# A change to a kernel

A Trainium2 kernel in raw Bass. Each change is traced through the code before it is run; then its result is given, and at the end why.

## The inputs

From the reference program:

~~~python
kernel_name = 'mk_xattn_ffn_d2_seqx_r8_2cc2ec'
~~~

The reference program's inputs, by name, type and shape:

~~~text
x: float32 [8, 256, 128]
ctx_768: float32 [8, 256, 96]
L0_xattn_Wq: float32 [128, 1024]
L0_xattn_Wk: float32 [96, 1024]
L0_xattn_Wv: float32 [96, 1024]
L0_xattn_Wo: float32 [1024, 128]
L0_xattn_bo: float32 [128]
L0_ffn_Wg: float32 [8, 128]
L0_ffn_W1: float32 [8, 512, 128]
L0_ffn_b1: float32 [8, 512]
L0_ffn_Wo: float32 [128, 256]
L0_ffn_bo: float32 [128]
L1_xattn_q_w: float32 [128, 128]
L1_xattn_q_b: float32 [128]
L1_xattn_k_w: float32 [96, 128]
L1_xattn_k_b: float32 [128]
L1_xattn_v_w: float32 [96, 128]
L1_xattn_v_b: float32 [128]
L1_xattn_ln_g: float32 [128]
L1_xattn_ln_b: float32 [128]
L1_xattn_tln_g: float32 [96]
L1_xattn_tln_b: float32 [96]
L1_ffn_clip_x: float32 [1]
L1_ffn_clip_down: float32 [1]
L1_ffn_w_gate: float32 [352, 128]
L1_ffn_w_up: float32 [352, 128]
L1_ffn_w_down: float32 [128, 352]
~~~

## The kernel

This version passes the check below. Parts that the changes do not touch are left out, as marked.

~~~python
from contextlib import ExitStack
import concourse.bass as bass
from concourse import mybir
F32 = mybir.dt.float32
F16 = mybir.dt.float16
BF16 = mybir.dt.bfloat16
ALU = mybir.AluOpType
ACT = mybir.ActivationFunctionType
AX = mybir.AxisListType
P = 128
B = 8
S = 256
QT = S // P
NT = B * QT
N = B * S
D = 128
C = 96
H0 = 16
DH0 = 64
E = 8
# ... lines 21 to 39 left out
def cross_ffn_network(nc, x, ctx_tok, ctx_t, l0_wq_t, l0_wk_t, l0_wv, l0_wo, l0_bo, f0_wg, f0_w1, f0_b1,
                      f0_wo_t, f0_bo, l1_qw, l1_qb, l1_kw, l1_kb, l1_vw, l1_vb, l1_g, l1_b, l1_tg, l1_tb,
                      f1_cx, f1_cd, f1_wg, f1_wu, f1_wd, out, stop=99, dump=None):
    with ExitStack() as ctx:
        def sb(name, shape, dt=F32):
            return ctx.enter_context(nc.sbuf_tensor(name, shape, dt))
        def sem(name):
            return ctx.enter_context(nc.semaphore(name))
        banks = [ctx.enter_context(nc.psum_tensor(f"bank{i}", [P, 512], F32)) for i in range(8)]
        height = [min(P, FF - P * i) for i in range(FT)]
        xres = sb("xres", [P, NT, D])
        ident = sb("ident", [P, P])
        ctx_halves = sb("ctx_halves", [P, 2 * N], F16)
        ctx_hi, ctx_lo = ctx_halves[:, 0:N], ctx_halves[:, N:2 * N]
        zt_halves = sb("zt_halves", [P, 2 * N], F16)
        zt_hi, zt_lo = zt_halves[:, 0:N], zt_halves[:, N:2 * N]
# ... lines 56 to 60 left out
        mv = sb("mv", [P, NT, 2])
        var_eps = sb("var_eps", [P, NT])
        rstd = sb("rstd", [P, NT])
        minus_half = sb("minus_half", [P, NT])
# ... lines 65 to 74 left out
        arena_v = sb("arena_v", [P, NT * H0 * (2 * DH0 + 1)], F16)
        arena_o = sb("arena_o", [P, NT * H0 * DH0])
        v_hi = arena_v[:, 0:NT * H0 * (DH0 + 1)].rearrange("p (t h d) -> p t h d", t=NT, h=H0)
        v_lo = arena_v[:, NT * H0 * (DH0 + 1):].rearrange("p (t h d) -> p t h d", t=NT, h=H0)
        o_all = arena_o[:, :].rearrange("p (t h d) -> p t h d", t=NT, h=H0)
        at = 0
        def temp(width):
            nonlocal at
            at += width
            return arena_o[:, at - width:at]
        wq_t = temp(H0 * P).rearrange("p (h d) -> p h d", h=H0)
        wk_t = temp(H0 * P).rearrange("p (h c) -> p h c", h=H0)
        ctx_raw = temp(N)
        wv_raw = temp(H0 * DH0)
        z0 = temp(NT * D).rearrange("p (t d) -> p t d", t=NT)
# ... lines 90 to 96 stand in the diff
        p0_mm, p0_hi, p0_lo = sem("p0_mm"), sem("p0_hi"), sem("p0_lo")
        NM = H0 // 4
        NV = NT * 2
        Z_AT = NM + NV
        HH = H0 // 2
# ... lines 102 to 125 stand in the diff
                                        ALU.add)
# ... lines 127 to 133 stand in the diff
                    act.wait_ge(p0_mm, n + 1)
                    nc.scalar.activation(m_hi[:, 4 * n:4 * n + 4, :],
                                         banks[n % 8][:, :].rearrange("p (h c) -> p h c", h=4)[:, :, 0:C],
                                         ACT.Copy).then_inc(p0_hi, 1)
                def value_halves(k):
                    for j in range(8):
                        act.wait_ge(p0_mm, k * 8 + (NM + j + 1))
                        nc.scalar.activation(v_hi[:, k * 4 + j // 2, HH * (j % 2):HH * (j % 2) + HH, 0:DH0],
                                             banks[(NM + j) % 8][:, :].rearrange("p (h d) -> p h d", h=HH),
                                             ACT.Copy).then_inc(p0_hi, 1)
                with act.Fori(0, NV // 8) as k:
                    value_halves(k)
                for n in range(NT // 4):
                    act.wait_ge(p0_mm, Z_AT + n + 1)
                    nc.scalar.activation(zt_hi[:, 512 * n:512 * n + 512], banks[(Z_AT + n) % 8][:, :],
                                         ACT.Copy).then_inc(p0_hi, 1)
# ... lines 150 to 159 stand in the diff
                for t in range(NT):
                    dve.wait_ge(st0, t + 1)
# ... lines 162 to 177 stand in the diff
                                            banks[n % 8][:, :].rearrange("p (h c) -> p h c", h=4)[:, :, 0:C],
                                            m_hi[:, 4 * n:4 * n + 4, :], ALU.subtract).then_inc(p0_lo, 1)
                with dve.Fori(0, NV // 8) as k:
                    for j in range(8):
                        heads = slice(HH * (j % 2), HH * (j % 2) + HH)
                        dve.wait_ge(p0_hi, k * 8 + (NM + j + 1))
                        nc.vector.tensor_tensor(v_lo[:, k * 4 + j // 2, heads, :],
                                                banks[(NM + j) % 8][:, :].rearrange("p (h d) -> p h d", h=HH),
                                                v_hi[:, k * 4 + j // 2, heads, 0:DH0],
                                                ALU.subtract).then_inc(p0_lo, 1)
                for n in range(NT // 4):
                    dve.wait_ge(p0_hi, Z_AT + n + 1)
                    nc.vector.tensor_tensor(zt_lo[:, 512 * n:512 * n + 512], banks[(Z_AT + n) % 8][:, :],
                                            zt_hi[:, 512 * n:512 * n + 512], ALU.subtract).then_inc(p0_lo, 1)
            @block.tensor
# ... lines 193 to 205 stand in the diff
                        wait(pe, p0_lo, k * 8 + (NM + j - 7))
                        tokens = bass.ds(k * 512 + (j // 2) * P, P)
                        heads = slice(512 * (j % 2), 512 * (j % 2) + 512)
                        bank = banks[(NM + j) % 8]
                        nc.tensor.matmul(bank[:, :], ctx_hi[0:C, tokens], wv_hi[0:C, heads], start=True, stop=False)
                        nc.tensor.matmul(bank[:, :], ctx_lo[0:C, tokens], wv_hi[0:C, heads], start=False, stop=False)
                        nc.tensor.matmul(bank[:, :], ctx_hi[0:C, tokens], wv_lo[0:C, heads], start=False,
                                         stop=True).then_inc(p0_mm, 1)
# ... lines 214 to 221 stand in the diff
                        last = nc.tensor.transpose(banks[(Z_AT + n) % 8][:, P * j:P * j + P], z0[:, 4 * n + j, :],
                                                   ident[:, :])
                    last.then_inc(p0_mm, 1)
        scratch = ExitStack()
        def sb1(name, shape, dt=F32):
            return scratch.enter_context(nc.sbuf_tensor(name, shape, dt))
        RING = 4
        t_hi = sb1("t_hi", [P, H0, S], F16)
        t_lo = sb1("t_lo", [P, H0, S], F16)
        p32 = sb1("p32", [P, 2, QT * S])
        p_hi = sb1("p_hi", [P, RING, QT * S], F16)
        p_lo = sb1("p_lo", [P, RING, QT * S], F16)
# ... lines 234 to 240 left out
        SCALE0 = DH0 ** -0.5
        t_done, t_hi_ready, t_lo_ready, max_done, max_read = (
            sem(n) for n in ("t_done", "t_hi_ready", "t_lo_ready", "max_done", "max_read"))
        shift_in_psum, shift_read, scores_done, p32_ready, lo_ready, pv_done, sum_inverted, o_read = (
            sem(n) for n in ("shift_in_psum", "shift_read", "scores_done", "p32_ready", "lo_ready",
                             "pv_done", "sum_inverted", "o_read"))
        shift_row = [sem("shift_row_even"), sem("shift_row_odd")]
# ... lines 248 to 259 left out
        with nc.Block() as block:
            @block.tensor
            def _(pe):
# ... lines 263 to 271 left out
                def maxima(b, s):
# ... lines 273 to 275 left out
                    for q in range(QT):
                        last = nc.tensor.matmul(max_bank[s % 2][:, S * q:S * q + S],
                                                t_hi[0:C, s % H0, P * q:P * q + P], ctx_hi[0:C, keys],
                                                start=True, stop=True)
                    last.then_inc(max_done, 1)
                def shift(b, s):
                    pe.wait_ge(max_read, count(b, s) + 4)
                    wait(pe, shift_read, b * 4 + s // 4)
                    nc.tensor.transpose(o_bank[0][0:4 * QT, SHIFT_AT:SHIFT_AT + P], neg_max[:, (s // 4) % 2, :],
                                        ident[:, :]).then_inc(shift_in_psum, 1)
                def scores(b, s):
# ... lines 287 to 292 left out
                    for k in range(QT):
                        dst = score_bank[s % 2][:, S * k:S * k + S]
                        keys = bass.ds((b + s // H0) * S + P * k, P)
                        nc.tensor.matmul(dst, ctx_hi[0:C + 1, keys], t_hi[0:C + 1, h, :], start=True, stop=False)
                        nc.tensor.matmul(dst, ctx_hi[0:C, keys], t_lo[0:C, h, :], start=False, stop=False)
                        last = nc.tensor.matmul(dst, ctx_lo[0:C, keys], t_hi[0:C, h, :], start=False, stop=True)
                    last.then_inc(scores_done, 1)
                def values(b, s):
# ... lines 301 to 304 left out
                    for q in range(QT):
                        c0 = (DH0 + 1) * (2 * q + left)
                        dst = o_bank[(s // 2) % 2][:, c0:c0 + DH0 + 1]
                        for k in range(QT):
                            tile = b * QT + (s // H0 * QT + k)
                            w = slice(S * k + P * q, S * k + P * q + P)
                            nc.tensor.matmul(dst, p_hi[:, r, w], v_hi[:, tile, h, :], start=(k == 0), stop=False)
                            nc.tensor.matmul(dst[:, 0:DH0], p_hi[:, r, w], v_lo[:, tile, h, :], start=False, stop=False)
                            last = nc.tensor.matmul(dst, p_lo[:, r, w], v_hi[:, tile, h, :], start=False,
                                                    stop=(k == QT - 1))
                    last.then_inc(pv_done, 1)
                def step(b, s):
                    if not isinstance(b, int):
# ... lines 318 to 322 left out
                        work_out(pe, counts, [v[:, t, u % H0, :] for t in tiles for v in (v_hi, v_lo)])
# ... lines 324 to 335 left out
            def _(act):
# ... lines 337 to 343 left out
                def t_halves(b, s):
# ... lines 345 to 347 left out
                    nc.scalar.activation(t_hi[0:C, h:h + 2, :],
                                         t_bank[(s // 2) % 2][0:C, :].rearrange("p (h q) -> p h q", h=2),
                                         ACT.Copy).then_inc(t_hi_ready, 1)
# ... lines 351 to 357 left out
            def _(pool):
                def step(b, s):
                    if there(b, s):
# ... lines 361 to 363 left out
                        nc.gpsimd.tensor_tensor(p_lo[:, r, :], p32[:, s % 2, :], p_hi[:, r, :],
                                                ALU.subtract).then_inc(lo_ready, 1)
                steps(pool, step)
            @block.vector
            def _(dve):
                def t_rest(b, s):
# ... lines 370 to 372 left out
                    nc.vector.tensor_tensor(t_lo[0:C, h:h + 2, :],
                                            t_bank[(s // 2) % 2][0:C, :].rearrange("p (h q) -> p h q", h=2),
                                            t_hi[0:C, h:h + 2, :], ALU.subtract).then_inc(t_lo_ready, 1)
# ... lines 376 to 390 left out
                def output(b, s):
# ... lines 392 to 395 left out
                    nc.vector.reciprocal(rsum[:, g, :, :], o[:, :, :, DH0]).then_inc(sum_inverted, 1)
                    dve.wait_ge(sum_inverted, pair + 1)
                    nc.vector.tensor_tensor(o_all[:, bass.ds((b + s // H0) * QT, QT), h:h + 2, :], o[:, :, :, 0:DH0],
                                            rsum[:, g, :, :].unsqueeze(3).to_broadcast([P, QT, 2, DH0]),
                                            ALU.mult).then_inc(o_read, 1)
# ... lines 401 to 422 left out
        if stop == 1:
            done = sem("done")
# ... lines 425 to 432 left out
        at = 0
# ... lines 434 to 477 left out
        ld4, ld4c, ldw6 = sem("ld4"), sem("ld4c"), sem("ldw6")
        rows_zero, rows_ones, zc_ones, rows_filled, gains_in = (
            sem(n) for n in ("rows_zero", "rows_ones", "zc_ones", "rows_filled", "gains_in"))
        stc, mvc, vec, rsc, zc_ready, bias_done, bias_read, zct_done, zct_read, v1_done, v1_read = (
            sem(n) for n in ("stc", "mvc", "vec", "rsc", "zc_ready", "bias_done", "bias_read", "zct_done", "zct_read",
# ... lines 483 to 495 left out
        earlier = sb1("earlier", [P, E, E])
# ... lines 497 to 501 left out
        ld_w1, ld_wg, ld_b1, ld_f0 = sem("ld_w1"), sem("ld_wg"), sem("ld_b1"), sem("ld_f0")
        o_t_done, o_t_read, y1_done, x1_ready = (
            sem(n) for n in ("o_t_done", "o_t_read", "y1_done", "x1_ready"))
        st1, mv1, ve1, rs1, z1_ready, z1t_done, z1_hi_ready, z1_lo_ready = (
            sem(n) for n in ("st1", "mv1", "ve1", "rs1", "z1_ready", "z1t_done", "z1_hi_ready", "z1_lo_ready"))
        wg_shifted, wgt_done, wgt_hi_ready, wgt_lo_ready, gates_done = (
            sem(n) for n in ("wg_shifted", "wgt_done", "wgt_hi_ready", "wgt_lo_ready", "gates_done"))
        w1_shifted, w1_bias, w1t_done, w1t_hi_ready, w1t_lo_ready = (
            sem(n) for n in ("w1_shifted", "w1_bias", "w1t_done", "w1t_hi_ready", "w1t_lo_ready"))
        masks_set, route, prob_ready, logits_read, logits_shifted, weights_scaled = (
            sem(n) for n in ("masks_set", "route", "prob_ready", "logits_read", "logits_shifted", "weights_scaled"))
# ... lines 513 to 518 left out
        with nc.Block() as block:
# ... lines 520 to 539 left out
            def _(pe):
                for i in range(LAST):
# ... lines 542 to 548 left out
                    if i == LAG_PROJECT:
                        pe.wait_ge(wg_shifted, 2)
                        nc.tensor.transpose(z_bank[:, 0:E], wg_shift[:, :], ident[0:E, 0:E]).then_inc(wgt_done, 1)
# ... lines 552 to 568 left out
                    if 0 <= t < NT:
# ... lines 570 to 572 left out
                        nc.tensor.transpose(z_bank[:, 0:P], z1[:, t % 2, :], ident[:, :]).then_inc(z1t_done, 1)
# ... lines 574 to 624 left out
            def _(act):
                for i in range(LAST):
                    t = i
                    if t < NT:
                        act.wait_ge(o_t_done, t + 1)
                        wait(act, y1_done, t - 1)
                        for half, bank in enumerate((o_front, o_back)):
                            nc.scalar.activation(o_t[:, t % 2, 4 * half:4 * half + 4, :],
                                                 bank[:, :].rearrange("p (c q) -> p c q", c=4), ACT.Copy).then_inc(o_t_read, 1)
# ... lines 634 to 638 left out
                    if i == BIAS_AT + 1:
                        act.wait_ge(bias_done, 1)
                        nc.scalar.activation(q_arr[:, :, :].rearrange("p g r -> p (g r)"), side_bank[1][:, :],
                                             ACT.Copy).then_inc(bias_read, 1)
                    if i == BIAS_AT + 2:
                        act.wait_ge(bias_done, 2)
                        nc.scalar.activation(v_arr[C:C + 1, :], side_bank[1][C:C + 1, 0:D], ACT.Copy).then_inc(bias_read, 1)
                    if i == BIAS_AT + 3:
                        act.wait_ge(bias_done, 3)
                        nc.scalar.activation(k_arr[C:C + 1, :, :].rearrange("p g r -> p (g r)"),
                                             side_bank[1][C:C + 1, :], ACT.Copy).then_inc(bias_read, 1)
                    if 0 <= i - 1 - ZC_AT < NT // 4:
                        n = i - 1 - ZC_AT
                        act.wait_ge(zct_done, n + 1)
                        nc.scalar.activation(zc_t[0:C, 512 * n:512 * n + 512], side_bank[1][0:C, :],
                                             ACT.Copy).then_inc(zct_read, 1)
                    if 0 <= i - 1 - V_AT < NT // 4:
                        n = i - 1 - V_AT
                        act.wait_ge(v1_done, n + 1)
                        nc.scalar.activation(v1[:, 4 * n:4 * n + 4, :],
                                             side_bank[1][:, :].rearrange("p (t d) -> p t d", t=4),
                                             ACT.Copy).then_inc(v1_read, 1)
                    if i == LAG_PROJECT:
                        act.wait_ge(wgt_done, 1)
                        nc.scalar.activation(wgt_hi[:, :], z_bank[:, 0:E], ACT.Copy, scale=W_SCALE).then_inc(wgt_hi_ready, 1)
                    t = i - LAG_ZT
                    if 0 <= t < NT:
                        act.wait_ge(z1t_done, t + 1)
                        nc.scalar.activation(zt_hi[:, P * t:P * t + P], z_bank[:, 0:P], ACT.Copy).then_inc(z1_hi_ready, 1)
                    if i in (3, 4, 5):
# ... lines 669 to 671 left out
                        for dst, src in ((k_rows, kw_ext), (q_rows, qw), (qb_rows, qb_row)):
                            nc.scalar.activation(dst[:, :, :, w], src[:, :].rearrange("p (g j d) -> p g j d", g=GT, j=4),
                                                 ACT.Copy).then_inc(rows_filled, 1)
                    t = i - LAG_GATE
                    if 0 <= t < NT:
                        act.wait_ge(gates_done, t + 1)
                        nc.scalar.activation(logits[:, t, :], g_bank[:, 0:E], ACT.Copy).then_inc(logits_read, 1)
# ... lines 679 to 685 left out
            def _(pool):
# ... lines 687 to 694 left out
                nc.gpsimd.affine_select(out=later[:, :, :], in_=later[:, :, :], compare_op=ALU.is_ge, fill=0.0,
                                        base=0, pattern=[[-1, E], [1, E]], channel_multiplier=0).then_inc(masks_set, 1)
                nc.gpsimd.affine_select(out=earlier[:, :, :], in_=earlier[:, :, :], compare_op=ALU.is_gt, fill=0.0,
                                        base=0, pattern=[[1, E], [-1, E]], channel_multiplier=0).then_inc(masks_set, 1)
                for t in range(NT):
                    n = t - W1_AT + 2
                    if 0 <= n < W1_UNITS:
                        pool.wait_ge(ld_w1, 16)
                        rows = slice(4 * n, 4 * n + 4)
                        nc.gpsimd.tensor_tensor(w1_raw[:, rows, 0:D - 1], w1_raw[:, rows, 0:D - 1],
                                                w1_raw[:, rows, D - 1:D].to_broadcast([P, 4, D - 1]),
                                                ALU.subtract).then_inc(w1_shifted, 1)
# ... lines 707 to 892 left out
        h_done, sig_ready, glu_ready, mixed, mix_t_done, mix_t_read, y2_done, x2_ready = (
            sem(n) for n in ("h_done", "sig_ready", "glu_ready", "mixed", "mix_t_done", "mix_t_read", "y2_done",
                             "x2_ready"))
        k_done, k_half_ready, k_mixed, k_zeroed, q_done, q_half_ready, q_mixed = (
            sem(n) for n in ("k_done", "k_half_ready", "k_mixed", "k_zeroed", "q_done", "q_half_ready", "q_mixed"))
        k_placed = [sem("k_placed_even"), sem("k_placed_odd")]
        x2_seen, st2, mv2, var2_ready, rs2, z2_ready, z2t_done, z2t_read = (
            sem(n) for n in ("x2_seen", "st2", "mv2", "var2_ready", "rs2", "z2_ready", "z2t_done", "z2t_read"))
        w6 = sem("w6")
# ... lines 902 to 919 left out
        with nc.Block() as block:
# ... lines 921 to 970 left out
            def _(act):
                def tile(k, r):
                    for e in range(E):
# ... lines 974 to 978 left out
                        if has(k, r) and e == AT_ZERO:
                            g = 2 * (r % 2)
                            nc.scalar.activation(k_zeros[:, :, g:g + 2, bass.ds((k + r // 2) * (S // 2), S // 2)],
                                                 zero[:, 0:1].unsqueeze(2).unsqueeze(3).to_broadcast([P, 4, 2, S // 2]),
                                                 ACT.Copy).then_inc(k_zeroed, 1)
                        if has(k, r) and e == AT_KEYS:
                            act.wait_ge(k_done, k * 2 + (r + 1))
                            wait(act, k_mixed, k * 2 + (r - 1))
                            nc.scalar.activation(k_half[:, r % 2, :, :], kq_bank[:, :].rearrange("p (g n) -> p g n", g=2),
                                                 ACT.Copy).then_inc(k_half_ready, 1)
                        if has(k, r - 1) and e == AT_COPY:
                            act.wait_ge(mix_t_done, k * 2 + r)
                            nc.scalar.activation(mix_t[:, (r - 1) % 2, :, :],
                                                 mt_bank[:, 0:HF].rearrange("p (c q) -> p c q", q=P),
                                                 ACT.Copy).then_inc(mix_t_read, 1)
                        if has(k, r - LAG_Q) and e == AT_QUERIES:
                            act.wait_ge(q_done, k * 2 + (r - LAG_Q + 1))
                            wait(act, q_mixed, k * 2 + (r - LAG_Q - 1) if r > LAG_Q else 0)
                            nc.scalar.activation(q_half[:, r % 2, :, :], q_bank(k, r)[:, :].rearrange("p (g n) -> p g n", g=2),
                                                 ACT.Copy).then_inc(q_half_ready, 1)
                        if has(k, r - LAG_Z2) and e == AT_Z2T_READ:
                            act.wait_ge(z2t_done, k * 2 + (r - LAG_Z2 + 1))
                            nc.scalar.activation(z2_t[:, bass.ds((k * 2 + (r - LAG_Z2)) * P, P)], y2_bank[r % 2][:, P:2 * P],
                                                 ACT.Copy).then_inc(z2t_read, 1)
                tiles_of(act, tile)
            @block.vector
            def _(dve):
                nc.vector.memset(z2[:, :, D - 1:D], 1.0)
                def weight_scales():
# ... lines 1008 to 1016 left out
                    for i in range(FT):
                        p = height[i]
                        nc.vector.tensor_scalar(gu_scale[0:p, :, i], gu_max[0:p, :, i], 1.0 / QMAX, None, ALU.mult).then_inc(w6, 1)
                    nc.vector.tensor_scalar(wd_scale[:, :], wd_max[:, :], 1.0 / QMAX, None, ALU.mult).then_inc(w6, 1)
# ... lines 1021 to 1025 left out
                    nc.vector.tensor_scalar(wd_diag[:, :], ident[:, :], wd_scale[:, 0:1], None, ALU.mult).then_inc(w6, 1)
# ... lines 1027 to 1029 left out
                def tile(k, r):
                    if isinstance(k, int) and 2 * k + r == NT + LAG_Z2:
                        weight_scales()
                    for e in range(E):
                        if has(k, r):
# ... lines 1035 to 1039 left out
                            nc.vector.scalar_tensor_tensor(glu[:, e % 4, :], sig[:, e % 2, :],
                                                           gate[:, bass.ds(k * 2 + r, 1), e:e + 1].rearrange("p a b -> p (a b)"),
                                                           h_bank[e % 4][:, 0:HF], ALU.mult,
                                                           ALU.mult).then_inc(glu_ready, 1)
# ... lines 1044 to 1047 left out
                        if has(k, r - LAG_Z2) and e == AT_NORMAL:
                            dve.wait_ge(rs2, k * 2 + (r - LAG_Z2 + 1))
                            wait(dve, z2t_done, k * 2 + (r - LAG_Z2 - 1))
                            nc.vector.tensor_scalar(z2[:, r % 2, 0:D - 1],
                                                    xres[:, bass.ds(k * 2 + (r - LAG_Z2), 1), 0:D - 1]
                                                    .rearrange("p t d -> p (t d)"), mv_x2[:, r % 2, 0:1],
                                                    rstd_x2[:, r % 2:r % 2 + 1], ALU.subtract, ALU.mult).then_inc(z2_ready, 1)
# ... lines 1055 to 1057 left out
                    if has(k, r - 1):
# ... lines 1059 to 1061 left out
                        nc.vector.tensor_tensor(row, y2_bank[p][:, 0:D].unsqueeze(1), row, ALU.add).then_inc(x2_ready, 1)
# ... lines 1063 to 1073 left out
            def _(pool):
                def tile(k, r):
                    for e in range(1, E):
# ... lines 1077 to 1084 left out
                        if has(k, r - LAG_Z2) and e == AT_NORMAL - 1:
                            p = slice(r % 2, r % 2 + 1)
                            pool.wait_ge(var2_ready, k * 2 + (r - LAG_Z2 + 1))
                            nc.gpsimd.tensor_tensor(rstd_x2[:, p], var_x2[:, p], minus_half[:, 0:1], ALU.pow).then_inc(rs2, 1)
# ... lines 1089 to 1106 left out
        if stop == 3:
            done = sem("done")
            with nc.Block() as block:
                @block.sync
                def _(sp):
                    sp.dma_start(out, xres[:, :, :]).then_inc(done, 16)
# ... lines 1113 to 1116 left out
        at = GT * N // 2
# ... lines 1118 to 1126 left out
        max1_done, max1_read, shift1_done, shift1_read, scores1_done, p1_ready, staged, pv1_done = (
            sem(n) for n in ("max1_done", "max1_read", "shift1_done", "shift1_read", "scores1_done", "p1_ready",
                             "staged", "pv1_done"))
        y1_read, y1t_done, y1_inverted, y1t_read, x3_ready = (
            sem(n) for n in ("y1_read", "y1t_done", "y1_inverted", "y1t_read", "x3_ready"))
        shift1_row = [sem("shift1_row_even"), sem("shift1_row_odd")]
# ... lines 1133 to 1143 left out
        with nc.Block() as block:
            @block.tensor
            def _(pe):
# ... lines 1147 to 1154 left out
                def shift(b, s):
                    pe.wait_ge(max1_read, count(b, s) + 4)
                    wait(pe, shift1_read, group(b, s))
                    nc.tensor.transpose(shift_bank[0:4 * QT, 0:P], neg_max1[:, (s // 4) % 2, :],
                                        ident[:, :]).then_inc(shift1_done, 1)
# ... lines 1160 to 1213 left out
            def _(act):
                def shift_out(b, s):
# ... lines 1216 to 1218 left out
                    nc.scalar.activation(neg_max1_t[:, g, :], shift_bank[0:4 * QT, 0:P], ACT.Copy).then_inc(shift1_read, 1)
                def step(b, s):
# ... lines 1221 to 1229 left out
                    if u % 4 == 0 and there(b, u):
                        act.wait_ge(pv1_done, count(b, u) + 4)
                        wait(act, y1t_done, group(b, u) - 1)
                        nc.scalar.activation(y_sb[:, (u // 4) % 2, :], y_bank[(u // 4) % 2][:, 0:S],
                                             ACT.Copy).then_inc(y1_read, 1)
                steps1(act, step)
            @block.vector
            def _(dve):
# ... lines 1238 to 1245 left out
                def finish(b, s):
# ... lines 1247 to 1252 left out
                    nc.vector.tensor_tensor(y_norm[:, g, :, :, :], y[:, :, :, 0:DH1],
                                            y_inv[:, g, :, :].unsqueeze(3).to_broadcast([P, QT, 4, DH1]),
                                            ALU.mult).then_inc(y1t_read, 1)
# ... lines 1256 to 1269 left out
            def _(pool):
                def on_grid(n):
                    def put(dst, inv):
                        if n == 0:
                            return nc.gpsimd.tensor_scalar(dst, dst, inv, MAGIC, ALU.mult, ALU.add)
                        if n == 1:
                            return nc.gpsimd.tensor_scalar(dst, dst, MAGIC + QMAX, MAGIC - QMAX - 1.0, ALU.min, ALU.max)
                        return nc.gpsimd.tensor_scalar(dst, dst, MAGIC, None, ALU.subtract)
# ... lines 1278 to 1283 left out
                def step(b, s):
# ... lines 1285 to 1294 left out
                    if u % 4 == 0 and there(b, u):
                        h = u % H1
                        pool.wait_ge(y1t_read, b * GT + (u // 4 + 1))
                        rows = xres[:, bass.ds((b + u // H1) * QT, QT), DH1 * h:DH1 * h + 4 * DH1]
# ... lines 1299 to 1313 left out
        if stop == 5:
            done = sem("done")
            with nc.Block() as block:
                @block.sync
                def _(sp):
                    sp.dma_start(out, xres[:, :, :]).then_inc(done, 16)
# ... lines 1320 to 1322 left out
        CH = N // 512
        at = 0
        z3 = temp_v(N).rearrange("p (t d) -> p t d", t=NT)
        grid = temp_v(N)
        gated = temp_v(512 * 2).rearrange("p (r n) -> p r n", r=2)
        hidden = arena_o[:, 0:FT * N].rearrange("p (i n) -> p i n", i=FT)
        hidden_q = arena_o[:, FT * N:FT * N + FT * N // 2].bitcast(BF16).rearrange("p (i n) -> p i n", i=FT)
        gu_t = sb1("gu_t", [D, 2, FT * P], BF16)
        wd_t = sb1("wd_t", [P, FT, D], BF16)
        x_q = zt_halves[:, 0:N].bitcast(BF16)
        wd_row = sb1("wd_row", [P, D])
        clips = sb1("clips", [P, 2])
# ... lines 1335 to 1347 left out
        h_cleared, ld6, mv3, ve3, rs3, wt_done, wt_read, z3_ready, clip_ready, x_chain = (
            sem(n) for n in ("h_cleared", "ld6", "mv3", "ve3", "rs3", "wt_done", "wt_read", "z3_ready", "clip_ready",
                             "x_chain"))
        x_reduced, z3t_done, grid_ready, xq_ready, gu_done, gated_ready, hidden_ready, h_maxed, h_reduced = (
            sem(n) for n in ("x_reduced", "z3t_done", "grid_ready", "xq_ready", "gu_done", "gated_ready",
                             "hidden_ready", "h_maxed", "h_reduced"))
        x_topped, on_grid = sem("x_topped"), sem("on_grid")
        h_grid, hq_ready, y3_done, y3_read, out_ready, stored, h_chain = (
            sem(n) for n in ("h_grid", "hq_ready", "y3_done", "y3_read", "out_ready", "stored", "h_chain"))
        UNITS_H = FT * CH
        with nc.Block() as block:
            @block.sync
            def _(sp):
                sp.dma_start(clips[:, 0:1], f1_cx.partition_broadcast(P)).then_inc(ld6, 16)
                sp.dma_start(clips[:, 1:2], f1_cd.partition_broadcast(P)).then_inc(ld6, 16)
                for c in range(CH):
                    sp.wait_ge(out_ready, c + 1)
                    sp.dma_start(out[:, 4 * c:4 * c + 4, :], xres[:, 4 * c:4 * c + 4, :]).then_inc(stored, 16)
                sp.wait_ge(stored, 16 * CH)
            @block.gpsimd
            def _(pool):
                pool.wait_ge(ve3, 1)
                for c in range(CH):
                    four = slice(4 * c, 4 * c + 4)
                    nc.gpsimd.tensor_tensor(rstd[:, four], var_eps[:, four], minus_half[:, four], ALU.pow).then_inc(rs3, 1)
                pool.wait_ge(x_chain, 1)
                nc.gpsimd.partition_all_reduce(x_all[:, :], x_max[:, :], P, bass.bass_isa.ReduceOp.max).then_inc(x_reduced, 1)
                pool.wait_ge(h_chain, 1)
                nc.gpsimd.partition_all_reduce(h_all[:, :], h_top[:, :], P, bass.bass_isa.ReduceOp.max).then_inc(h_reduced, 1)
            @block.scalar
# ... lines 1378 to 1383 stand in the diff
                                         bias=-MAGIC).then_inc(xq_ready, 1)
                act.wait_ge(x_chain, 5)
                for n in range(UNITS_H):
                    i = n // CH
                    p = height[i]
                    act.wait_ge(gu_done, n + 1)
                    wait(act, hidden_ready, n - 1)
                    nc.scalar.activation(gated[0:p, n % 2, :], banks[4 + 2 * (n % 2)][0:p, :], ACT.Silu,
                                         scale=gu_cols[0:p, 0, i:i + 1]).then_inc(gated_ready, 1)
                for m in range(UNITS_H):
                    i, c = m % FT, m // FT
                    w = slice(512 * c, 512 * c + 512)
                    p = height[i]
                    act.wait_ge(h_grid, m + 1)
                    nc.scalar.activation(hidden_q[0:p, i, w], hidden[0:p, i, w], ACT.Copy, bias=-MAGIC).then_inc(hq_ready, 1)
            @block.vector
            def _(dve):
                for t in range(NT):
                    nc.vector.bn_aggr(mv[:, t, :], stats[:, t, :]).then_inc(mv3, 1)
                nc.vector.memset(h_max[:, :], 0.0).then_inc(h_cleared, 1)
                dve.wait_ge(mv3, NT)
                nc.vector.tensor_scalar(var_eps[:, :], mv[:, :, 1], LN_EPS, None, ALU.add).then_inc(ve3, 1)
# ... lines 1406 to 1412 left out
                for c in range(CH):
                    dve.wait_ge(rs3, c + 1)
                    for t in range(4 * c, 4 * c + 4):
                        nc.vector.tensor_scalar(z3[:, t, :], xres[:, t, :], mv[:, t, 0:1], rstd[:, t:t + 1],
                                                ALU.subtract, ALU.mult).then_inc(z3_ready, 1)
# ... lines 1418 to 1424 left out
                nc.vector.tensor_scalar(x_scale[:, :], x_all[:, :], clip_sig[:, 0:1], 1.0 / QMAX, ALU.mult, ALU.mult)\
# ... lines 1426 to 1428 left out
                nc.vector.tensor_scalar(gu_cols[:, :, 0:FT - 1], gu_scale[:, :, 0:FT - 1], x_scale[:, 0:1], None,
                                        ALU.mult).then_inc(x_chain, 1)
                p = height[FT - 1]
                nc.vector.tensor_scalar(gu_cols[0:p, :, FT - 1], gu_scale[0:p, :, FT - 1], x_scale[0:p, 0:1], None,
                                        ALU.mult).then_inc(x_chain, 1)
                dve.wait_ge(x_chain, 5)
                for n in range(CH + 1):
                    if n < CH:
                        dve.wait_ge(z3t_done, n + 1)
                        nc.vector.tensor_scalar(grid[:, 512 * n:512 * n + 512], banks[4 + n][:, :], x_inv[:, 0:1], MAGIC,
                                                ALU.mult, ALU.add).then_inc(on_grid, 1)
# ... lines 1440 to 1446 left out
                for n in range(UNITS_H + 1):
                    if n < UNITS_H:
# ... lines 1449 to 1451 left out
                        nc.vector.scalar_tensor_tensor(place(n), banks[5 + 2 * (n % 2)][0:p, :], gu_cols[0:p, 1, i:i + 1],
                                                       gated[0:p, n % 2, :], ALU.mult, ALU.mult).then_inc(hidden_ready, 1)
# ... lines 1454 to 1460 left out
                nc.vector.tensor_scalar(h_scale[:, :], h_all[:, :], clip_sig[:, 1:2], 1.0 / QMAX, ALU.mult, ALU.mult)\
# ... lines 1462 to 1465 left out
                nc.vector.tensor_scalar(wd_row[:, :], banks[3][:, 0:D], h_scale[:, 0:1], None, ALU.mult).then_inc(h_chain, 1)
                dve.wait_ge(h_chain, 4)
                order = [CH * i + c for c in range(CH) for i in range(FT)]
                for m in range(UNITS_H + 1):
                    if m < UNITS_H:
                        h = place(order[m])
                        nc.vector.tensor_scalar(h, h, h_inv[0:height[order[m] // CH], 0:1], MAGIC, ALU.mult,
# ... lines 1473 to 1477 left out
                for c in range(CH):
                    dve.wait_ge(y3_done, c + 1)
                    nc.vector.tensor_tensor(y_part[:, c % 2, :, :], banks[4 + c][:, :].rearrange("p (t d) -> p t d", t=4),
                                            wd_row[:, :].unsqueeze(1).to_broadcast([P, 4, D]), ALU.mult).then_inc(y3_read, 1)
                    dve.wait_ge(y3_read, c + 1)
                    nc.vector.tensor_tensor(xres[:, 4 * c:4 * c + 4, :], xres[:, 4 * c:4 * c + 4, :], y_part[:, c % 2, :, :],
                                            ALU.add).then_inc(out_ready, 1)
            @block.tensor
            def _(pe):
                for side in range(2):
                    for i in range(FT):
                        p = height[i]
                        last = nc.tensor.transpose(banks[side][:, P * i:P * i + p], gu_raw[0:p, side, i, :], ident[0:p, 0:p])
# ... lines 1491 to 1564 left out
~~~

## The check

Each version is built for the chip and then run in the instruction-level simulator with its race detector on. The run must end, and the outputs must be finite and agree with the reference within bounds. A version can fail by a data race, a semaphore race, a deadlock, NaN or inf, wrong values, a read of memory that it has not written, or a refusal by the build. The simulator fills memory that was never written with NaN and refuses most reads of bytes that still belong to an earlier tile.

## Change 1, to the kernel above

~~~diff
--- before.py
+++ after.py
@@ -90,7 +90,7 @@
         wv_hi = temp(H0 * DH0 // 2).bitcast(F16)
         wv_lo = temp(H0 * DH0 // 2).bitcast(F16)
         ld_x, ld_ctx, ld_wq, ld_wk, ld_wv, ld_wo = (sem(f"ld_{n}") for n in ("x", "ctx", "wq", "wk", "wv", "wo"))
-        pads, idents, consts = sem("pads"), sem("idents"), sem("consts")
+        pads, fills = sem("pads"), sem("fills")
         st0, mv0, ve0, rs0, z0_ready = (sem(n) for n in ("st0", "mv0", "ve0", "rs0", "z0_ready"))
         ctx_hi_ready, ctx_lo_ready, wv_hi_ready, wv_lo_ready = (
             sem(n) for n in ("ctx_hi_ready", "ctx_lo_ready", "wv_hi_ready", "wv_lo_ready"))
@@ -102,24 +102,35 @@
         with nc.Block() as block:
             @block.sync
             def _(sp):
-                sp.dma_start(xres[:, :, :], x).then_inc(ld_x, 16)
                 sp.dma_start(ctx_raw[0:C, :], ctx_t).then_inc(ld_ctx, 16)
-                sp.dma_start(wv_raw[0:C, :], l0_wv).then_inc(ld_wv, 16)
                 sp.dma_start(wq_t[0:DH0, :, :], l0_wq_t).then_inc(ld_wq, 16)
                 sp.dma_start(wk_t[0:DH0, :, 0:C], l0_wk_t).then_inc(ld_wk, 16)
+                sp.dma_start(wv_raw[0:C, :], l0_wv).then_inc(ld_wv, 16)
+                sp.dma_start(xres[:, :, :], x).then_inc(ld_x, 16)
                 sp.dma_start(wo[:, :, :], l0_wo).then_inc(ld_wo, 16)
                 sp.dma_start(bo_bc[:, :], l0_bo.partition_broadcast(P)).then_inc(ld_wo, 16)
             @block.gpsimd
             def _(pool):
-                nc.gpsimd.memset(minus_half[:, :], -0.5).then_inc(consts, 1)
-                nc.gpsimd.memset(ident[:, :], 0.0).then_inc(idents, 1)
-                pool.wait_ge(idents, 1)
+                nc.gpsimd.memset(wk_t[DH0:P, :, :], 0.0).then_inc(fills, 1)
+                pool.wait_ge(fills, 1)
+                nc.gpsimd.memset(ident[:, :], 0.0).then_inc(fills, 1)
+                pool.wait_ge(fills, 2)
                 nc.gpsimd.affine_select(out=ident[:, :], in_=ident[:, :], compare_op=ALU.not_equal, fill=1.0,
-                                        base=0, pattern=[[-1, P]], channel_multiplier=1).then_inc(idents, 1)
+                                        base=0, pattern=[[-1, P]], channel_multiplier=1).then_inc(fills, 1)
+                pool.wait_ge(fills, 3)
+                nc.gpsimd.memset(ctx_hi[C:C + 1, :], 1.0).then_inc(fills, 1)
+                pool.wait_ge(fills, 4)
+                nc.gpsimd.memset(v_hi[:, :, :, DH0:DH0 + 1], 1.0).then_inc(fills, 1)
+                nc.gpsimd.memset(minus_half[:, :], -0.5).then_inc(fills, 1)
                 pool.wait_ge(ve0, 1)
-                pool.wait_ge(consts, 1)
+                pool.wait_ge(fills, 6)
                 nc.gpsimd.tensor_tensor(rstd[:, :], var_eps[:, :], minus_half[:, :], ALU.pow).then_inc(rs0, 1)
-                pool.wait_ge(z0_ready, NT)
+                nc.gpsimd.tensor_tensor(z0[:, :, :], xres[:, :, :], mv[:, :, 0:1].to_broadcast([P, NT, D]),
+                                        ALU.subtract).then_inc(z0_ready, 1)
+                pool.wait_ge(rs0, 1)
+                pool.wait_ge(z0_ready, 1)
+                nc.gpsimd.tensor_tensor(z0[:, :, :], z0[:, :, :], rstd[:, :].unsqueeze(2).to_broadcast([P, NT, D]),
+                                        ALU.mult).then_inc(z0_ready, 1)
                 pool.wait_ge(ld_wo, 32)
                 nc.gpsimd.tensor_tensor(xres[:, :, :], xres[:, :, :],
                                         bo_bc[:, :].unsqueeze(1).to_broadcast([P, NT, D]),
@@ -127,7 +138,9 @@
             @block.scalar
             def _(act):
                 act.wait_ge(ld_ctx, 16)
-                nc.scalar.activation(ctx_hi[0:C, :], ctx_raw[0:C, :], ACT.Copy).then_inc(ctx_hi_ready, 1)
+                for n in range(N // 512):
+                    w = slice(512 * n, 512 * n + 512)
+                    nc.scalar.activation(ctx_hi[0:C, w], ctx_raw[0:C, w], ACT.Copy).then_inc(ctx_hi_ready, 1)
                 act.wait_ge(ld_wv, 16)
                 nc.scalar.activation(wv_hi[0:C, :], wv_raw[0:C, :], ACT.Copy).then_inc(wv_hi_ready, 1)
                 for n in range(NM):
@@ -150,10 +163,15 @@
             @block.vector
             def _(dve):
                 nc.vector.memset(wq_t[DH0:P, :, :], 0.0).then_inc(pads, 1)
-                nc.vector.memset(wk_t[DH0:P, :, :], 0.0).then_inc(pads, 1)
                 nc.vector.memset(wk_t[0:DH0, :, C:P], 0.0).then_inc(pads, 1)
-                nc.vector.memset(ctx_hi[C:C + 1, :], 1.0)
-                nc.vector.memset(v_hi[:, :, :, DH0:DH0 + 1], 1.0)
+                for n in range(N // 512):
+                    w = slice(512 * n, 512 * n + 512)
+                    dve.wait_ge(ctx_hi_ready, n + 1)
+                    nc.vector.tensor_tensor(ctx_lo[0:C, w], ctx_raw[0:C, w], ctx_hi[0:C, w],
+                                            ALU.subtract).then_inc(ctx_lo_ready, 1)
+                dve.wait_ge(wv_hi_ready, 1)
+                nc.vector.tensor_tensor(wv_lo[0:C, :], wv_raw[0:C, :], wv_hi[0:C, :],
+                                        ALU.subtract).then_inc(wv_lo_ready, 1)
                 dve.wait_ge(ld_x, 16)
                 for t in range(NT):
                     nc.vector.bn_stats(stats[:, t, :], xres[:, t, :]).then_inc(st0, 1)
@@ -162,16 +180,6 @@
                     nc.vector.bn_aggr(mv[:, t, :], stats[:, t, :]).then_inc(mv0, 1)
                 dve.wait_ge(mv0, NT)
                 nc.vector.tensor_scalar(var_eps[:, :], mv[:, :, 1], LN_EPS, None, ALU.add).then_inc(ve0, 1)
-                dve.wait_ge(ctx_hi_ready, 1)
-                nc.vector.tensor_tensor(ctx_lo[0:C, :], ctx_raw[0:C, :], ctx_hi[0:C, :],
-                                        ALU.subtract).then_inc(ctx_lo_ready, 1)
-                dve.wait_ge(wv_hi_ready, 1)
-                nc.vector.tensor_tensor(wv_lo[0:C, :], wv_raw[0:C, :], wv_hi[0:C, :],
-                                        ALU.subtract).then_inc(wv_lo_ready, 1)
-                dve.wait_ge(rs0, 1)
-                for t in range(NT):
-                    nc.vector.tensor_scalar(z0[:, t, :], xres[:, t, :], mv[:, t, 0:1], rstd[:, t:t + 1],
-                                            ALU.subtract, ALU.mult).then_inc(z0_ready, 1)
                 for n in range(NM):
                     dve.wait_ge(p0_hi, n + 1)
                     nc.vector.tensor_tensor(m_lo[:, 4 * n:4 * n + 4, :],
@@ -193,13 +201,14 @@
             def _(pe):
                 pe.wait_ge(ld_wq, 16)
                 pe.wait_ge(ld_wk, 16)
-                pe.wait_ge(pads, 3)
+                pe.wait_ge(pads, 2)
+                pe.wait_ge(fills, 1)
                 for h in range(H0):
                     last = nc.tensor.matmul(banks[h // 4][:, P * (h % 4):P * (h % 4) + P],
                                             wq_t[:, h, :], wk_t[:, h, :], start=True, stop=True)
                     if h % 4 == 3:
                         last.then_inc(p0_mm, 1)
-                pe.wait_ge(ctx_lo_ready, 1)
+                pe.wait_ge(ctx_lo_ready, N // 512)
                 pe.wait_ge(wv_lo_ready, 1)
                 def values(k):
                     for j in range(8):
@@ -214,8 +223,8 @@
                 values(0)
                 with pe.Fori(1, NV // 8) as k:
                     values(k)
-                pe.wait_ge(idents, 2)
-                pe.wait_ge(z0_ready, NT)
+                pe.wait_ge(fills, 3)
+                pe.wait_ge(z0_ready, 2)
                 for n in range(NT // 4):
                     wait(pe, p0_lo, Z_AT + n - 7)
                     for j in range(4):
@@ -1378,6 +1387,7 @@
             def _(act):
                 act.wait_ge(ld6, 32)
                 nc.scalar.activation(clip_sig[:, :], clips[:, :], ACT.Sigmoid).then_inc(clip_ready, 1)
+                nc.scalar.activation(gated[:, 0, 0:2], clips[:, :], ACT.Silu)
                 for n in range(CH):
                     act.wait_ge(grid_ready, n + 1)
                     nc.scalar.activation(x_q[:, 512 * n:512 * n + 512], grid[:, 512 * n:512 * n + 512], ACT.Copy,
~~~

### Trace

1. The diff, hunk by hunk.
   - Semaphores: `idents` and `consts` go, `fills` comes. `pads` stays.
   - Sync queue: same DMAs, new order (ctx, wq, wk, wv, x, wo, bo).
   - Pool: one chain on `fills` writes `wk_t[DH0:P]`, `ident`, `ctx_hi[C:C+1]`, the ones column of `v_hi`, and `minus_half`. `z0` is now made by two Pool ops, with `z0_ready` reaching 2.
   - ACT: `ctx_hi` is written in N // 512 = 4 pieces, so `ctx_hi_ready` reaches 4.
   - DVE: three memsets leave, `ctx_lo` is made in 4 pieces, `wv_lo` moves ahead of the statistics, and the `z0` loop leaves.
   - PE: waits become `pads` 2, `fills` 1, `ctx_lo_ready` 4, `fills` 3, `z0_ready` 2.
   - Last block, ACT: a new Silu from `clips` into `gated[:, 0, 0:2]`.

2. The renamed semaphores. The first block's lines are all printed or in the diff. Its old waits on `idents` and `consts` were `pool.wait_ge(idents, 1)`, `pool.wait_ge(consts, 1)` and `pe.wait_ge(idents, 2)`, and all are replaced. Whether a later left-out line names `idents` or `consts` cannot be seen. No printed later line does. The semaphore count falls by one.

3. DMA order. Each of ctx, wq, wk, wv and x has its own semaphore, and each consumer waits 16. `ld_wo` collects two DMAs and is waited at 32, the full sum. The Trainium skill's page on DMA warns that issue order gives no completion order and that two DMAs sharing a semaphore are safe only at the whole count. Every wait keeps to that.

4. The `fills` counts.
   - `memset(wk_t[DH0:P])` gives 1, and Pool waits 1.
   - `memset(ident)` gives 2, and Pool waits 2.
   - `affine_select` gives 3, and Pool waits 3.
   - `memset(ctx_hi[C:C+1])` gives 4, and Pool waits 4.
   - The `v_hi` and `minus_half` memsets give 5 and 6 with no wait between them.

   Can some wait be met by a different increment? PE's `wait_ge(fills, 1)` can only be met by the first memset, since the second is issued after Pool sees 1. PE's `wait_ge(fills, 3)` can only be met by the `affine_select`. The one pair in flight together is 5 and 6, and the only wait above 4 is `pool.wait_ge(fills, 6)`, which needs both. Each value names one state.

5. The read after write inside Pool. `affine_select` reads `ident` after `wait_ge(fills, 2)`, and the pow reads `minus_half` after `fills` 6. The GPSIMD page says consecutive Pool instructions are no barrier between cores; here each such read has a wait.

6. `wk_t` at the first matmul. Rows 0:64, columns 0:96 come from DMA (`ld_wk` 16). Rows 0:64, columns 96:128 come from DVE (`pads`). Rows 64:128 come from Pool (`fills` 1). `wq_t` rows 64:128 come from DVE (`pads`) and rows 0:64 from DMA. DVE increments `pads` exactly twice, so `wait_ge(pads, 2)` covers both. All 128 rows of both operands are written before h = 0 and h = 15 alike.

7. The ones column of `v_hi`. It used to be written by DVE ahead of `ctx_lo_ready`, hence ahead of ACT's writes to `v_hi`. Now Pool writes it with nothing ordering it against ACT's value copies. Do they share bytes? A row is 65 fp16 elements. ACT writes `0:DH0`, bytes 0 to 127 of each 130-byte row, and Pool writes element 64, bytes 128 and 129. DVE reads `0:DH0` too. They are disjoint. A detector working on bounding ranges would also have met the unordered, interleaved pair that the passing kernel has in `wk_t[0:DH0]` (DMA on columns 0:C, DVE on C:P), so bounding ranges are not what count. The column is first read by the `values` matmuls of the next block, after the block's end.

8. `ctx_hi[C:C+1, :]` starts at partition 96 and covers one row. ACT writes rows 0:96, and PE in this block reads `ctx_hi[0:C, tokens]`. Row 96 is first read in `scores`, one block later. No overlap.

9. The split context, n = 0..3. ACT writes columns 512n to 512n+511 and raises `ctx_hi_ready` to n+1. DVE waits n+1 and reads the same columns of `ctx_raw` and `ctx_hi`. The increments come from one strict-FIFO engine, so n+1 names the n-th piece. For n = 0, value 1 covers columns 0:512; for n = 3, value 4 covers 1536:2048. DVE's read of `ctx_raw` is behind ACT's `ld_ctx` wait through that semaphore. PE waits `ctx_lo_ready` 4, the total, which also implies all of `ctx_hi`. `wv_lo` waits `wv_hi_ready`, behind `ld_wv`, and PE waits `wv_lo_ready`.

10. `z0` on Pool. `wait_ge(ve0, 1)`: DVE raises `ve0` after `ld_x` 16 and `mv0` 16, so `xres`, all of `mv` and `var_eps` are complete. The pow writes `rstd` and raises `rs0`. The subtraction reads `xres` and `mv[:, :, 0:1]` broadcast to [128, 16, 128] and raises `z0_ready` to 1. Then come waits for `rs0` 1 and `z0_ready` 1, then the in-place product with `rstd` broadcast, raising it to 2. The first op alone can make 1. The values are (x − mean)·rstd, the same two operations as the removed `tensor_scalar`. All operands are in SBUF, as Pool requires.

11. The removed `pool.wait_ge(z0_ready, NT)` guarded the `xres` bias add from DVE's reads. Who reads the old `xres` now? Pool's subtraction, finished by `wait_ge(z0_ready, 1)`, and DVE's `bn_stats`, finished before `ve0`. The bias add follows both. It does not touch `z0`, so the second product may still be running. PE's transposes wait `z0_ready` 2 and `fills` 3 for `ident`.

12. Waiting cycles. Pool needs only `ve0` and DMA. DVE reaches `ve0` after ACT's ctx and wv copies, which need only DMA. ACT's later copies need `p0_mm`, from PE, which needs `pads`, `fills` 1 and DMA. PE's values need `ctx_lo_ready` and `p0_lo`; DVE reaches the `p0_lo` loops without waiting for Pool. No cycle appears.

13. The new Silu. It follows `wait_ge(ld6, 32)`, so both clip columns are filled on 128 partitions. The output is [P, 2] fp32 in SBUF at the start of `gated`, legal for ACT. Is it ordered with the real write for n = 0? ACT's x_q copies follow it on the strict-FIFO engine. The first real Silu needs `gu_done`, whose producing matmuls must use `x_q`, though the PE lines are left out. DVE reads `gated` only after the real Silu. The dummy values are overwritten.

14. Does the early write hit live bytes? `z3`, `grid` and `gated` are separate `temp_v` pieces at float columns 0, 2048 and 4096. `arena_v` holds 33024 fp16, or 16512 fp32 columns, so the write is inside. Earlier users are behind the block boundary. `gu_raw` is still read by PE in this block, and its placement is in left-out lines; no printed line puts it under `gated`. That remains an unseen risk.

15. Weighing. Every printed reader has a matching, unambiguous wait. The riskiest new access is Pool's in-place `xres` add after the removed `z0_ready` NT wait, closed by `pool.wait_ge(z0_ready, 1)` together with `ve0`. Next is the early `gated` write, whose only open question is unseen placement. The forecast is that the version passes.

Verdict before the run: it passes the check (chance of passing: 86 in 100).

### Result

The version passed the check.

## Why change 1 passed

A near version failed with a data race:

~~~text
RaceCondition: Serialization hazard (Pool instruction with Q7 core 0 writing SBUF partitions 64-79 then Pool instruction with Q7 core 4 writing SBUF partitions 64-79): the earlier instruction is Pool instruction #5 and engine Pool is only synchronized with Pool instructions through #4 when the current instruction issues; two Q7 cores both reading, or both writing, the same 16 SBUF partitions at the same time can corrupt data and hang the Pool engine (seen on trn2 hardware). Make the Pool engine wait for the earlier instruction's completion before it issues the current one.
Earlier instruction:
[cut]
~~~

From that version to this one (the hunks that bear on the fault; 6 others are left out):

~~~diff
--- before.py
+++ after.py
@@ -91,5 +91,5 @@
         wv_lo = temp(H0 * DH0 // 2).bitcast(F16)
         ld_x, ld_ctx, ld_wq, ld_wk, ld_wv, ld_wo = (sem(f"ld_{n}") for n in ("x", "ctx", "wq", "wk", "wv", "wo"))
-        pads, idents, consts = sem("pads"), sem("idents"), sem("consts")
+        pads, fills = sem("pads"), sem("fills")
         st0, mv0, ve0, rs0, z0_ready = (sem(n) for n in ("st0", "mv0", "ve0", "rs0", "z0_ready"))
         ctx_hi_ready, ctx_lo_ready, wv_hi_ready, wv_lo_ready = (
@@ -112,15 +112,17 @@
             @block.gpsimd
             def _(pool):
-                nc.gpsimd.memset(wk_t[DH0:P, :, :], 0.0).then_inc(pads, 1)
-                nc.gpsimd.memset(wk_t[0:DH0, :, C:P], 0.0).then_inc(pads, 1)
-                nc.gpsimd.memset(minus_half[:, :], -0.5).then_inc(consts, 1)
-                nc.gpsimd.memset(ident[:, :], 0.0).then_inc(idents, 1)
-                pool.wait_ge(idents, 1)
+                nc.gpsimd.memset(wk_t[DH0:P, :, :], 0.0).then_inc(fills, 1)
+                pool.wait_ge(fills, 1)
+                nc.gpsimd.memset(ident[:, :], 0.0).then_inc(fills, 1)
+                pool.wait_ge(fills, 2)
                 nc.gpsimd.affine_select(out=ident[:, :], in_=ident[:, :], compare_op=ALU.not_equal, fill=1.0,
-                                        base=0, pattern=[[-1, P]], channel_multiplier=1).then_inc(idents, 1)
-                nc.gpsimd.memset(ctx_hi[C:C + 1, :], 1.0)
-                nc.gpsimd.memset(v_hi[:, :, :, DH0:DH0 + 1], 1.0)
+                                        base=0, pattern=[[-1, P]], channel_multiplier=1).then_inc(fills, 1)
+                pool.wait_ge(fills, 3)
+                nc.gpsimd.memset(ctx_hi[C:C + 1, :], 1.0).then_inc(fills, 1)
+                pool.wait_ge(fills, 4)
+                nc.gpsimd.memset(v_hi[:, :, :, DH0:DH0 + 1], 1.0).then_inc(fills, 1)
+                nc.gpsimd.memset(minus_half[:, :], -0.5).then_inc(fills, 1)
                 pool.wait_ge(ve0, 1)
-                pool.wait_ge(consts, 1)
+                pool.wait_ge(fills, 6)
                 nc.gpsimd.tensor_tensor(rstd[:, :], var_eps[:, :], minus_half[:, :], ALU.pow).then_inc(rs0, 1)
                 nc.gpsimd.tensor_tensor(z0[:, :, :], xres[:, :, :], mv[:, :, 0:1].to_broadcast([P, NT, D]),
~~~

The easiest place to break is the Pool chain of fills. The message gives the deciding rule: two Q7 cores must not both write the same 16 partitions at once. Cores count from the operand's start partition, a settled fact.

`memset(wk_t[DH0:P, :, :], 0.0)` starts at 64, so core 0 writes partitions 64-79. Any full-height fill starts at 0, so there core 4 writes 64-79. In this version `pool.wait_ge(fills, 1)` stands between that memset and `memset(ident[:, :], 0.0)`.

The near version put no wait after the `wk_t[DH0:P]` memset. Its next fill, `wk_t[0:DH0, :, C:P]`, covers only partitions 0-63, and then came `memset(minus_half[:, :], -0.5)`. The reported cores and partitions fit that first memset and, likely, `minus_half`; the message text naming the pair is cut.

The same rule applies to `ctx_hi[C:C + 1, :]`: it starts at 96, so its core 0 writes there, as core 6 does in the full-height operations. `pool.wait_ge(fills, 3)` and `pool.wait_ge(fills, 4)` fence it on both sides. The `v_hi` and `minus_half` memsets both start at 0, so each core keeps its own partitions and needs no wait between them. Removing only the waits at 3 or 4 was not run.

On a chip. No chip run of this version is shown, and a pass in the simulator leaves that open.

The trace in hindsight. The forecast was right. The semaphore counts in step 4, the operand coverage in step 6 and the `xres` ordering in step 11 hold on recount.

The trace reached the pass without the main risk. Step 5 checked only a read after a write in Pool, and steps 7 and 8 compared bytes against other engines. None asked which Q7 core serves partitions 64-79 or 96-111 when start partitions differ, so the purpose of the waits at 1, 3 and 4 went unexplained. Step 15 named the `xres` add as riskiest instead.

Step 14 rested on left-out lines for the placement of `gated` and `gu_raw`. The pass settles that doubt for the simulator only.

To carry over. When memsets move to Pool, note each operand's start partition and require a completion wait or an explicit drain between any two Pool instructions, adjacent or not, whose different starts have two Q7 cores both reading, or both writing, the same 16 partitions, even when their buffers are disjoint.
